# A change to a kernel

A Trainium2 kernel in raw Bass. Each change is traced through the code before it is run; then its result is given, and at the end why.

## The inputs

From the reference program:

~~~python
kernel_name = 'mk_gnn_resnorm_d4_gnn_r64_0a89d3'
~~~

The reference program's inputs, by name, type and shape:

~~~text
x: float32 [100000, 48]
src: int32 [25000]
dst: int32 [25000]
edge_attr_40: float32 [25000, 40]
edge_attr_48: float32 [25000, 48]
edge_weight: float32 [25000]
node_type_119: int32 [100000]
node_vec: float32 [100000]
L0_gnn_eps: float32 [1]
L1_gnn_W: float32 [48, 48]
L1_gnn_b: float32 [48]
L2_gnn_W: float32 [48, 48]
L2_gnn_b: float32 [48]
L3_gnn_W1: float32 [48, 40]
L3_gnn_b1: float32 [48]
L3_gnn_W2: float32 [48, 48]
L3_gnn_b2: float32 [48]
L3_gnn_emb: float32 [119, 32]
L3_gnn_adaptW: float32 [32, 32]
L3_gnn_gamma: float32 [48]
L3_gnn_beta: float32 [48]
~~~

## The kernel

This version passes the check below. Parts that the changes do not touch are left out, as marked.

~~~python
from contextlib import ExitStack, contextmanager
import concourse.bass as bass
from concourse import mybir
P = 128
D = 48
N = 100000
CN = 784
NP = P * CN
E = 25000
CE = 196
EP = P * CE
R = 28
H = 14
NBLK = CE // R
DBLK = CN // R
PER = DBLK // NBLK
XW = 52
RW = 98
A_DIM = 40
Z = 120
G = 32
EPS = 1e-5
SORT_C = 256
# ... lines 24 to 27 left out
I32 = mybir.dt.int32
# ... lines 29 to 31 left out
    def __init__(self, sem, step=1):
        self.sem, self.step, self.n, self.turn = sem, step, 0, 0
    def add(self):
        self.n += self.step
        return self.step
    def up(self, times=1):
        self.n += self.step * times
        return self.now()
    def now(self):
        return self.turn + self.n
def sort_turns():
    now, turns = 0, []
# ... lines 44 to 49 left out
        now = (now + min(m, 8)) % 2
    return turns, now
@contextmanager
def loop(eng, times, per):
    with eng.Fori(0, times) as i:
        before = {c: c.n for c in per}
        for c, k in per.items():
            c.turn = i * (k * c.step)
        yield i
        for c, k in per.items():
            assert c.n - before[c] == k * c.step, (c.sem, c.n - before[c], k * c.step)
            c.turn = 0
    for c, k in per.items():
        c.n = before[c] + times * k * c.step
def bass_gnn(nc, A, OUT):
    ALU, ACT, X = mybir.AluOpType, mybir.ActivationFunctionType, mybir.AxisListType.X
    ctx = ExitStack()
    with ctx:
        def sb(name, shape, dt=F32):
            return ctx.enter_context(nc.sbuf_tensor(name, shape, dt))
# ... lines 70 to 81 left out
        REC = dram("edge_records", [EP, RW])
        SRT = dram("sorted_src", [P * SORT_C + 2], I32)
        def blk(table, k, w=D):
            return table.rearrange("(p c) d -> p c d", p=P)[:, bass.ds(k * R, R), 0:w]
        MG = sb("MG", [P, 1 + CE, D])
        M = MG[:, 1:1 + CE, :]
        XS = sb("XS", [P, CE, D])
# ... lines 89 to 100 stand in the diff
        std = sb("std", [P, 2, R])
        c2s = sb("c2s", [P, 1])
        srs = sb("srs", [P, 2, R])
        deg = sb("deg", [P, CN])
        srcI = sb("srcI", [P, CE], I32)
        dstI = sb("dstI", [P, CE], I32)
        dstS = sb("dstS", [P, CE], I32)
        key = sb("key", [P, CE])
        keyn = sb("keyn", [P, CE])
        cont = sb("cont", [P, CE])
# ... lines 111 to 114 left out
        put = sb("put", [P, CE], I32)
# ... lines 116 to 128 left out
        w1b = sb("w1b", [97, 96])
        w2b = sb("w2b", [97, 96])
        wm1 = sb("wm1", [A_DIM, D])
# ... lines 132 to 148 stand in the diff
        ohp = gflat[:, 2000:2000 + 2 * P].bitcast(BF16).rearrange("p (h c) -> p h c", h=4)
# ... lines 150 to 155 stand in the diff
        ohd = sq[:, :, :, :].rearrange("p h c d -> p (h c d)")[:, 0:R * Z // 2].bitcast(BF16).rearrange(
# ... lines 157 to 162 stand in the diff
        h1T = doflat[0:D + 1, 512:1024]
        zT = doflat[0:Z, 1024:2048]
        ejs = [doflat[:, 2048 + 128 * k:2048 + 128 * k + 4 * G].rearrange("p (c g) -> p c g", g=G) for k in range(2)]
        prod = sq[:, 1, R - 4:R, 0:G]
        gsum = doflat[:, 2400:2400 + 4 * D].rearrange("p (c d) -> p c d", d=D)
        lg = sb("lg", [P, 4])
        iotaz = sb("iotaz", [P, Z], BF16)
        cib = sb("cib", [P, R])
        restT = sb("restT", [D + 1, P])
        ew = t1[:, :]
        psT = [ps("psT0"), ps("psT1")]
        psA, psB, psC, psG = ps("psA"), ps("psB"), ps("psC"), ps("psG")
# ... lines 175 to 181 stand in the diff
            "fill0", "fill1", "ring_free", "kept", "scanned", "xs_free", "sc0", "sc1", "stage_free",
            "rows_ready", "rows_new", "idx_ready", "s_done",
            "h_ready", "trans", "hT_ready", "mm", "mm_used", "ask_act", "act_done", "ask_pe", "pe_done",
            "mlp_ld", "mlp_free", "hots", "mlp_t", "mlp_a", "mlp_o", "mlp_g", "mlp_used",
            "rec_ready", "rec_st", "srt_ready", "srt_st", "srt_ld")}
        FROM_DMA = ("consts", "edges", "ea48", "xa_ld0", "xa_ld1", "ld0", "ld1", "st0", "st1",
                    "fill0", "fill1", "sc0", "sc1", "mlp_ld", "rec_st", "srt_st", "srt_ld")
        def views(*names):
            return [Count(S[n], 16 if n in FROM_DMA else 1) for n in names]
        block = ctx.enter_context(nc.Block())
        @block.sync
        def _(sp):
            consts, edges, ea48 = views("consts", "edges", "ea48")
            for to, of in ((srcI[:, :], A["src"][1:EP + 1]), (dstI[:, :], A["dst"][1:EP + 1]),
                           (t0[:, :].bitcast(I32), A["dst"][2:EP + 2]), (cnt[:, :].bitcast(I32), A["dst"][0:EP]),
                           (ew, A["ew"])):
                sp.dma_start(to, of.rearrange("(p c) -> p c", p=P)).then_inc(edges.sem, edges.add())
# ... lines 199 to 205 stand in the diff
            sp.dma_start(c2e[:, :], A["eps"].broadcast_to([P, 1])).then_inc(consts.sem, consts.add())
            sp.dma_start(M, A["ea48"].rearrange("(p c) d -> p c d", p=P)).then_inc(ea48.sem, ea48.add())
            ld, st = views("ld0", "ld1"), views("st0", "st1")
            xld = views("xa_ld0", "xa_ld1")
            col_ready, = views("col_ready")
            def xa_load(h, k):
                sp.dma_start(din[:, h, :], blk(A["xaux"], k, XW).rearrange("p c d -> p (c d)")).then_inc(xld[h].sem, xld[h].add())
            def xa_store(h, k):
                sp.wait_ge(col_ready.sem, col_ready.up())
                sp.dma_start(blk(XA, k, XW).rearrange("p c d -> p (c d)"), din[:, h, :]).then_inc(st[h].sem, st[h].add())
            xa_load(0, 0)
            xa_load(1, 1)
            with loop(sp, DBLK // 2 - 1, {xld[0]: 1, xld[1]: 1, st[0]: 1, st[1]: 1, col_ready: 2}) as i:
                for h in range(2):
                    xa_store(h, 2 * i + h)
                for h in range(2):
                    sp.wait_ge(st[h].sem, st[h].now())
                    xa_load(h, 2 * i + 2 + h)
            for h in range(2):
                xa_store(h, DBLK - 2 + h)
            for h in range(2):
                sp.wait_ge(st[h].sem, st[h].now())
            sp.sem_inc(S["xa_done"], 1)
            in_free, out_ready = views("in_free", "out_ready")
            def load(h, k, table, w):
                sp.wait_ge(in_free.sem, in_free.up())
                sp.dma_start(din[:, h, 0:R * w], blk(table, k, w).rearrange("p c d -> p (c d)")).then_inc(ld[h].sem, ld[h].add())
            def store(h, k, tables):
                sp.wait_ge(out_ready.sem, out_ready.up())
                for buf, table in tables:
                    sp.dma_start(blk(table, k), buf[:, h, :, :]).then_inc(st[h].sem, st[h].add())
            def dense(table, w, tables, before=None):
                if before:
                    before()
                for h in range(2):
                    load(h, h, table, w)
                with loop(sp, DBLK // 2 - 1, {ld[0]: 1, ld[1]: 1, in_free: 2, out_ready: 2,
                                              st[0]: len(tables), st[1]: len(tables)}) as i:
# ... lines 244 to 247 left out
                for h in range(2):
                    store(h, DBLK - 2 + h, tables)
                for h in range(2):
                    sp.wait_ge(st[h].sem, st[h].now())
                sp.sem_inc(S["short_done"], 1)
            dense(A["xaux"], XW, [(do, X1), (dy, Y1)])
            dense(X1, D, [(do, X2)])
            mld, mfree = views("mlp_ld", "mlp_free")
# ... lines 256 to 261 stand in the diff
            sp.dma_start(recv[:, :, D:RW], GX[:, :, :]).then_inc(rec_st.sem, rec_st.add())
            sp.wait_ge(rec_ready.sem, rec_ready.up())
            sp.dma_start(recv[:, :, 0:D], M).then_inc(rec_st.sem, rec_st.add())
            srt_ready, srt_st, srt_ld = views("srt_ready", "srt_st", "srt_ld")
            sp.wait_ge(srt_ready.sem, srt_ready.up())
            sp.dma_start(SRT[1:P * SORT_C + 1].rearrange("(p c) -> p c", p=P), vb[:, :].bitcast(I32)).then_inc(srt_st.sem, srt_st.add())
            sp.dma_start(SRT[0:1].rearrange("(p c) -> p c", p=1), zero1[0:1, 0:1].bitcast(I32)).then_inc(srt_st.sem, srt_st.add())
            sp.wait_ge(srt_st.sem, srt_st.now())
            for at, to in ((1, t0), (2, keyn), (0, cont)):
                sp.dma_start(to[:, :].bitcast(I32), SRT[at:at + EP].rearrange("(p c) -> p c", p=P)).then_inc(srt_ld.sem, srt_ld.add())
            s_done, = views("s_done")
            def scattered():
                sp.wait_ge(s_done.sem, s_done.up(2))
            dense(X2, D, [(do, X3), (do, X3C)], scattered)
            dense(X3C, D, [(do, OUT)])
            sp.wait_ge(s_done.sem, s_done.up(2))
        @block.gpsimd
        def _(pool):
            own, = views("pool")
            fill, sc = views("fill0", "fill1"), views("sc0", "sc1")
            ring_free, rows_ready = views("ring_free", "rows_ready")
            idx_ready, short_done, edges, rec_st = views("idx_ready", "short_done", "edges", "rec_st")
            last_row = pool.to_reg(NP - 1)
            def indices(h, c, of):
                nc.gpsimd.tensor_copy(idx[:, h, :], of[:, bass.ds(c * H, H)]).then_inc(own.sem, own.add())
                pool.wait_ge(own.sem, own.now())
                pool.sem_inc(S["pool_turns"], 1)
            def gather(table, w, of):
                with loop(pool, NBLK, {own: 2, ring_free: 2, fill[0]: H, fill[1]: H}) as i:
                    for h in range(2):
                        pool.wait_ge(ring_free.sem, ring_free.up())
                        indices(h, 2 * i + h, of)
                        for t in range(H):
                            pool.indirect_dma_start(
                                ring[:, h, t, 0:w], None, table,
                                bass.IndirectOffsetOnAxis(ap=idx[:, h, t:t + 1], axis=0)).then_inc(fill[h].sem, fill[h].add())
                for h in range(2):
                    pool.wait_ge(fill[h].sem, fill[h].now())
            def scatter_turn(table, c, h, first):
                pool.wait_ge(rows_ready.sem, rows_ready.up())
                indices(h, c, put)
                for t in range(H):
                    pool.indirect_dma_start(
                        table, bass.IndirectOffsetOnAxis(ap=idx[:, h, t:t + 1], axis=0),
                        stage[:, h, t, :], None, bounds_check=last_row, oob_is_err=False).then_inc(sc[h].sem, sc[h].add())
                    if t == H // 2 and not first:
                        pool.wait_ge(sc[1 - h].sem, sc[1 - h].now())
                        pool.sem_inc(S["stage_free"], 1)
            def scatter(table):
                scatter_turn(table, 0, 0, True)
                scatter_turn(table, 1, 1, False)
                with loop(pool, NBLK - 1, {own: 2, rows_ready: 2, sc[0]: H, sc[1]: H}) as i:
# ... lines 314 to 318 left out
            pool.wait_ge(edges.sem, edges.up(6))
            gather(A["xaux"], XW, srcI)
# ... lines 321 to 331 left out
            gather(REC, RW, dstI)
            pool.wait_ge(short_done.sem, short_done.up())
            scatter(X3)
            gather(X3, D, dstS)
            pool.wait_ge(short_done.sem, short_done.up())
            scatter(OUT)
        @block.scalar
# ... lines 339 to 358 stand in the diff
                for h, u in units:
                    act.wait_ge(centered.sem, centered.up())
                    nc.scalar.activation(sq[:, h, :, :], u, ACT.Square).then_inc(S["squared"], 1)
            def roots(units, scale=1.0 / D):
                for h, u in units:
                    act.wait_ge(var_ready.sem, var_ready.up())
                    nc.scalar.activation(std[:, h, :], var[:, h, :], ACT.Sqrt, bias=lneps[:, 0:1],
                                         scale=scale).then_inc(S["std_ready"], 1)
            def norm(units, scale=1.0 / D):
                squares(units)
                roots(units, scale)
            def evacuate(groups=range(4)):
                for g in groups:
                    w = 256 if g == 3 else 512
                    act.wait_ge(trans.sem, trans.up())
                    nc.scalar.activation(hT[0:96, g % 2, 0:w], psT[g % 2][0:96, 0:w], ACT.Copy
                                         ).then_inc(S["hT_ready"], 1)
            def to_stage(of, i):
                act.wait_ge(rows_new.sem, rows_new.up())
                for h in range(2):
                    act.wait_ge(stage_free.sem, stage_free.up())
                    nc.scalar.activation(stage[:, h, :, :], of[:, bass.ds((2 * i + h) * H, H), :], ACT.Copy
                                         ).then_inc(S["rows_ready"], 1)
            def function(of, what=ACT.Sqrt):
                act.wait_ge(ask.sem, ask.up())
                nc.scalar.activation(of, of, what).then_inc(S["act_done"], 1)
            pair = [(0, du[:, 0, :, :]), (1, du[:, 1, :, :])]
            with loop(act, NBLK, {own: 4, fill[0]: H, fill[1]: H}) as i:
                for h in range(2):
                    cols = bass.ds((2 * i + h) * H, H)
                    take(h, [(XS[:, cols, :], ring[:, h, :, 0:D]),
                             (zs[:, cols], ring[:, h, :, D + 1].bitcast(I32))])
            function(deg[:, :])
            with loop(act, NBLK, {own: 8, fill[0]: H, fill[1]: H, xs_free: 2, centered: PER + 1,
                                  var_ready: PER + 1, ask: 1}) as i:
                act.wait_ge(xs_free.sem, xs_free.up(2))
                for h in range(2):
                    cols = bass.ds((2 * i + h) * H, H)
                    take(h, [(XS[:, cols, :], ring[:, h, :, 0:D]),
                             (nv[:, cols], ring[:, h, :, D]),
                             (zd[:, cols], ring[:, h, :, D + 1].bitcast(I32)),
                             (dg[:, cols], ring[:, h, :, D + 3])])
                for _ in range(PER // 2):
                    norm(pair, c2s[:, 0:1])
                function(cib[:, :])
                norm([(0, su[:, :, :])])
            def short1(i, last=False):
                to_stage(M, i)
                for q in range(PER // 2):
                    ahead = not (last and q == PER // 2 - 1)
                    evacuate()
                    squares(pair)
                    if ahead:
                        evacuate((0, 1))
                    roots(pair)
# ... lines 414 to 416 left out
            with loop(act, NBLK - 1, {stage_free: 2, rows_new: 1, centered: PER, var_ready: PER, trans: 4 * PER}) as i:
                short1(i)
# ... lines 419 to 425 stand in the diff
                    act.wait_ge(mt.sem, mt.up())
                    nc.scalar.activation(eaT, psT[0][0:A_DIM, :], ACT.Copy).then_inc(S["mlp_a"], 1)
                operands()
                for g in range(R // 4):
                    act.wait_ge(mo.sem, mo.up())
                    nc.scalar.activation(ejs[g % 2], (psB, psC)[g % 2][:, 4 * G:8 * G].rearrange("p (c g) -> p c g", g=G),
                                         ACT.Copy).then_inc(S["mlp_a"], 1)
                    act.wait_ge(mt.sem, mt.up())
# ... lines 434 to 447 stand in the diff
                    take(h, [(XS[:, cols, :], ring[:, h, :, 0:D])])
# ... lines 449 to 467 stand in the diff
                to_stage(XS, i)
        @block.tensor
        def _(pe):
# ... lines 471 to 477 stand in the diff
                T.transpose(psG[0:D + 1, 0:P], tail[:, :], ident[:, :]).then_inc(S["pe_done"], 1)
            def flip_back(at):
                pe.wait_ge(ask.sem, ask.up())
                T.transpose(psG[:, P:P + D + 1], shT[:, at:at + P], ident[0:D + 1, 0:D + 1]).then_inc(S["pe_done"], 1)
            def product(blocks, weights):
# ... lines 483 to 493 left out
                for k in range(4 * len(blocks)):
                    g = k % 4
                    pe.wait_ge(hT_ready.sem, hT_ready.up())
                    pe.wait_ge(mm_used.sem, mm_used.up())
# ... lines 498 to 503 left out
            T.matmul(psG[0:Z, 0:G], embT[:, :], adT[:, :], start=True, stop=True).then_inc(S["pe_done"], 1)
# ... lines 505 to 516 left out
            with loop(pe, CE // 4 - 2, {hot: 4}) as i:
# ... lines 518 to 528 left out
            hots, mld, ma, mused = views("hots", "mlp_ld", "mlp_a", "mlp_used")
            with loop(pe, NBLK, {hots: 1, mld: 1, ma: 4 * R // 4, mused: R // 4}) as i:
# ... lines 531 to 541 left out
                pe.sem_inc(S["pe_turns"], 1)
                operands(0)
                for g in range(R // 4):
                    bank = (psB, psC)[g % 2]
                    pe.wait_ge(ma.sem, ma.up())
# ... lines 547 to 552 left out
                    pe.wait_ge(ma.sem, ma.up())
                    pe.sem_inc(S["pe_turns"], 1)
# ... lines 555 to 557 left out
                    pe.wait_ge(ma.sem, ma.up(2))
# ... lines 559 to 564 left out
            su_rows = su[:, :, :].rearrange("p c d -> p (c d)")
            def products(weights):
                with loop(pe, NBLK, {h_ready: 1, hT_ready: 4, mm_used: 4}) as i:
# ... lines 568 to 584 left out
        def _(dve):
            V = nc.vector
            own, = views("dve")
            def one(instruction):
                instruction.then_inc(own.sem, own.add())
                dve.wait_ge(own.sem, own.now())
            def along(t, w=D):
                return t.unsqueeze(2).broadcast_to([P, t.shape[1], w])
            def down(t, n=R):
                return t.unsqueeze(1).broadcast_to([P, n, t.shape[1]])
# ... lines 595 to 601 stand in the diff
                dve.wait_ge(act_done.sem, act_done.up())
            def ask_pe():
                dve.sem_inc(S["ask_pe"], 1)
                dve.wait_ge(pe_done.sem, pe_done.up())
# ... lines 606 to 613 stand in the diff
            dve.sem_inc(mm_used.sem, mm_used.up(4))
            dve.sem_inc(S["in_free"], 2)
            dve.wait_ge(pe_done.sem, pe_done.up())
            one(V.tensor_copy(eaw[:, :], psG[0:Z, 0:G]))
            def flipped(to, column):
                one(V.tensor_copy(tail[:, :], column.broadcast_to([P, D + 1])))
                ask_pe()
                one(V.tensor_copy(to[:, :], psG[0:D + 1, 0:P]))
            def order(key, after, before):
                V.tensor_tensor(end[:, :], key, after, ALU.not_equal).then_inc(own.sem, own.add())
                one(V.tensor_tensor(cont[:, :], key, before, ALU.is_equal))
                V.tensor_scalar(carry[:, 0:1], end[:, CE - 1:CE], -1.0, 1.0, ALU.mult, ALU.add).then_inc(own.sem, own.add())
                one(V.tensor_scalar(pre[:, :], key, key[:, 0:1], cont[:, 0:1], ALU.is_equal, ALU.mult))
# ... lines 627 to 633 left out
            dve.wait_ge(S["edges"], 16 * 6)
            V.tensor_copy(key[:, :], dstI[:, :]).then_inc(own.sem, own.add())
            V.tensor_copy(keyn[:, :], t0[:, :].bitcast(I32)).then_inc(own.sem, own.add())
            one(V.tensor_copy(dg[:, :], cnt[:, :].bitcast(I32)))
# ... lines 638 to 642 left out
            one(V.tensor_copy(keyn[:, :].bitcast(I32), tmpf))
            one(V.tensor_copy(parf, keyn[:, :].bitcast(I32)))
# ... lines 645 to 651 left out
            with loop(dve, CE // R, {counted: R}) as i:
                for t in range(R):
                    g = t % 4
                    dve.wait_ge(counted.sem, counted.up())
                    V.tensor_scalar(ohp[:, g, :], iota[:, 0:P], parf[:, bass.ds(i * R + t, 1)], None, ALU.is_equal)
                    V.tensor_scalar(ohc[:, g, :], iota[:, :], colf[:, bass.ds(i * R + t, 1)], None, ALU.is_equal
                                    ).then_inc(S["hot"], 1)
# ... lines 659 to 672 stand in the diff
                                  deg[:, bass.ds((2 * i + h) * R, R)]).then_inc(S["col_ready"], 1)
# ... lines 674 to 683 stand in the diff
            def counts(of):
                one(V.tensor_tensor_scan(cnt[:, :], cont[:, :], of, 0.0, ALU.mult, ALU.add))
            def carries(with_counts):
                V.memset(shT[:, 0:1], 0.0).then_inc(own.sem, own.add())
                V.tensor_copy(tail[:, 0:D], M[:, CE - 1, :]).then_inc(own.sem, own.add())
# ... lines 689 to 696 left out
            def carried(cols, mask=pre, n=R):
                one(V.tensor_tensor(su[:, :, :], along(mask[:, cols]), down(carry[:, 0:D]), ALU.mult))
                one(V.tensor_tensor(M[:, cols, :], M[:, cols, :], su[:, :, :], ALU.add))
            def norm(units, factor=None, free=False, stores=False, keep=None):
                for h, x, u, out in units:
                    V.tensor_reduce(mu[:, h, :], x, X, ALU.add).then_inc(own.sem, own.add())
                dve.wait_ge(own.sem, own.now())
                for h, x, u, out in units:
                    V.scalar_tensor_tensor(u, along(mu[:, h, :]), -1.0 / D, x, ALU.mult, ALU.add
                                           ).then_inc(S["centered"], 1)
                for h, x, u, out in units:
                    dve.wait_ge(squared.sem, squared.up())
                    if free:
                        dve.sem_inc(S["in_free"], 1)
                    V.tensor_reduce(var[:, h, :], sq[:, h, :, :], X, ALU.add).then_inc(S["var_ready"], 1)
                for h, x, u, out in units:
                    dve.wait_ge(std_ready.sem, std_ready.up())
                    V.reciprocal(srs[:, h, :], std[:, h, :]).then_inc(own.sem, own.add())
                    if keep:
                        V.tensor_copy(keep(h), var[:, h, :]).then_inc(own.sem, own.add())
                dve.wait_ge(own.sem, own.now())
                for h, x, u, out in units:
                    if stores:
                        dve.wait_ge(st[h].sem, st[h].now())
                    if factor is None:
                        V.tensor_tensor(out, u, along(srs[:, h, :]), ALU.mult).then_inc(own.sem, own.add())
                    else:
                        V.scalar_tensor_tensor(out, u, factor, along(srs[:, h, :]), ALU.mult, ALU.mult
                                               ).then_inc(own.sem, own.add())
                dve.wait_ge(own.sem, own.now())
            NORM1, NORM2 = 3, 6
            DU = [du[:, h, :, :] for h in range(2)]
            DO = [do[:, h, :, :] for h in range(2)]
            pair = [(h, DU[h], DU[h], DO[h]) for h in range(2)]
# ... lines 731 to 738 left out
            with loop(dve, NBLK, per) as i:
                for q in range(PER // 2):
# ... lines 741 to 743 left out
                    for h in range(2):
                        V.tensor_tensor(dy[:, h, :, :], DO[h], along(deg[:, bass.ds((PER * i + 2 * q + h) * R, R)]), ALU.mult
                                        ).then_inc(S["out_ready"], 1)
                        st[h].n += 32
                dve.wait_ge(kept.sem, kept.up(2))
                cols = bass.ds(i * R, R)
# ... lines 750 to 753 left out
                one(V.scalar_tensor_tensor(su[:, :, :], XS[:, cols, :], c2e[:, 0:1], M[:, cols, :], ALU.mult, ALU.add))
                norm([(0, su[:, :, :], su[:, :, :], XS[:, cols, :])])
                one(V.tensor_tensor(M[:, cols, :], XS[:, cols, :], along(cib[:, :]), ALU.mult))
                dve.sem_inc(S["rows_new"], 1)
            def taken(h, x):
                for g in range(4):
                    n = 4 if g == 3 else 8
                    dve.wait_ge(mm.sem, mm.up())
                    V.scalar_tensor_tensor(DU[h][:, 8 * g:8 * g + n, :],
                                           psO[g][:, 0:n * D].rearrange("p (c d) -> p c d", d=D), 0.0,
                                           x(g, n), ALU.max, ALU.add).then_inc(mm_used.sem, mm_used.add())
            with loop(dve, NBLK, {own: 2 * NORM2, mm: 16, mm_used: 16, ld[0]: 2, ld[1]: 2, st[0]: 2, st[1]: 2,
                                  squared: PER, std_ready: PER}) as i:
                for q in range(PER // 2):
# ... lines 768 to 770 left out
                    dve.wait_ge(mm_used.sem, mm_used.now())
                    dve.sem_inc(S["in_free"], 2)
                    norm(pair, stores=True)
                    for h in range(2):
                        st[h].n += 16
                    dve.sem_inc(S["out_ready"], 2)
            for h in range(2):
                dve.wait_ge(st[h].sem, st[h].now())
# ... lines 779 to 783 left out
            one(V.tensor_scalar(t1[:, :], t1[:, :], -3.14159265358979 / 6, 3.14159265358979 / 2, ALU.mult, ALU.add))
            ask_act()
            one(V.scalar_tensor_tensor(t1[:, :], t1[:, :], 1.0, t0[:, :], ALU.add, ALU.mult))
# ... lines 787 to 813 stand in the diff
                                        ejs[g % 2], ALU.mult))
                    one(V.tensor_reduce(lg[:, :], prod, X, ALU.add))
                    dve.wait_ge(mg.sem, mg.up())
                    one(V.tensor_tensor(gsum, (psG, psT[1])[g % 2][:, 0:4 * D].rearrange(
                        "p (c d) -> p c d", d=D), along(lg[:, :]), ALU.add))
                    dve.sem_inc(S["mlp_used"], 1)
# ... lines 820 to 825 stand in the diff
            carries(False)
            one(V.tensor_scalar(t0[:, :], cnt[:, :], 1.0, None, ALU.max))
            ask_act()
# ... lines 829 to 834 left out
            def update_by_product():
                with loop(dve, NBLK, {own: 2 + 1 + NORM1, mm: 4, mm_used: 4, squared: 1, std_ready: 1}) as i:
                    cols = bass.ds(i * R, R)
                    carried(cols)
                    one(V.tensor_tensor(su[:, :, :], M[:, cols, :], along(t0[:, cols]), ALU.mult))
                    dve.sem_inc(S["h_ready"], 1)
                    taken(0, lambda g, n: XS[:, bass.ds(i * R + 8 * g, n), :])
                    dve.wait_ge(mm_used.sem, mm_used.now())
                    norm([(0, DU[0], DU[0], XS[:, cols, :])])
                    dve.sem_inc(S["rows_new"], 1)
            update_by_product()
            one(V.tensor_tensor(M, XS[:, :, :], along(end[:, :]), ALU.mult))
            one(V.tensor_scalar(t0[:, :], end[:, :], -1.0, 1.0, ALU.mult, ALU.add))
            for f in range(D):
                V.tensor_tensor_scan(M[:, ::-1, f], t0[:, ::-1], M[:, ::-1, f], 0.0, ALU.mult, ALU.add).then_inc(own.sem, own.add())
            dve.wait_ge(own.sem, own.now())
            V.memset(shT[:, P:P + 1], 0.0).then_inc(own.sem, own.add())
            one(V.tensor_copy(tail[:, 0:D], M[:, 0, :]))
# ... lines 853 to 857 left out
            with loop(dve, NBLK, {own: 3}) as i:
                cols = bass.ds(i * R, R)
                carried(cols, suf)
                one(V.tensor_tensor(M[:, cols, :], M[:, cols, :], along(t1[:, cols]), ALU.mult))
            dve.sem_inc(S["rec_ready"], 1)
            one(V.tensor_copy(va[0:SORT_P, :], vb[0:SORT_P, :].bitcast(I32)))
            one(V.memset(vb[96:P, :], 3.4028234e38))
            one(V.tensor_scalar(vb[0:SORT_P, :], va[0:SORT_P, :], float(HALF_NODES), float(65536 - HALF_NODES),
                                ALU.is_ge, ALU.mult))
            one(V.scalar_tensor_tensor(va[0:SORT_P, :], va[0:SORT_P, :], 256.0, vb[0:SORT_P, :], ALU.add, ALU.add))
# ... lines 868 to 873 stand in the diff
                lo, hi = (now[0][:, :].rearrange("p (b two d) -> p b two d", two=2, d=d)[:, :, j, :] for j in range(2))
                a, b = (now[1][:, :].rearrange("p (b two d) -> p b two d", two=2, d=d)[:, :, j, :] for j in range(2))
# ... lines 876 to 878 left out
            def turned():
                dve.sem_inc(S["ask_pe"], 1)
                dve.wait_ge(pe_done.sem, pe_done.up())
                one(V.tensor_copy(now[1][:, :], psT[0][:, 0:SORT_C]))
# ... lines 883 to 886 left out
            for m in range(1, 16):
                if m >= 9:
                    one(V.tensor_scalar(now[0][:, :], now[0][:, :], psgn[:, m - 8:m - 7], None, ALU.mult))
                elif m == 8:
                    negate(7)
                    one(V.tensor_scalar(now[0][:, :], now[0][:, :], psgn[:, 0:1], None, ALU.mult))
# ... lines 893 to 903 left out
            assert now[0] is vb
# ... lines 905 to 907 left out
            one(V.tensor_scalar(dstI[:, :], t0[:, :].bitcast(I32), 0x7FFF, None, ALU.bitwise_and))
            for t in (t0, keyn, cont):
                V.tensor_scalar(t[:, :].bitcast(I32), t[:, :].bitcast(I32), 15, None, ALU.logical_shift_right).then_inc(own.sem, own.add())
            dve.wait_ge(own.sem, own.now())
            V.tensor_copy(key[:, :], t0[:, :].bitcast(I32)).then_inc(own.sem, own.add())
            V.tensor_copy(dg[:, :], keyn[:, :].bitcast(I32)).then_inc(own.sem, own.add())
            one(V.tensor_copy(cnt[:, :], cont[:, :].bitcast(I32)))
# ... lines 915 to 921 left out
            with loop(dve, NBLK, {own: 2 * (4 + NORM2), ld[0]: 2, ld[1]: 2, st[0]: 4, st[1]: 4,
                                  squared: PER, std_ready: PER}) as i:
                for q in range(PER // 2):
# ... lines 925 to 929 left out
                    norm(pair, stores=True, keep=lambda h: deg[:, bass.ds((PER * i + 2 * q + h) * R, R)])
                    for h in range(2):
                        st[h].n += 32
# ... lines 933 to 940 left out
            def short3(i):
                for h in range(2):
                    dve.wait_ge(ld[h].sem, ld[h].up())
                    V.tensor_tensor(DU[h], along(deg[:, bass.ds((2 * i + h) * R, R)]), down(rows[:, 1, :]), ALU.mult
                                    ).then_inc(own.sem, own.add())
                dve.wait_ge(own.sem, own.now())
                for h in range(2):
                    V.scalar_tensor_tensor(DU[h], DU[h], 1.0, wide(h, D), ALU.add, ALU.mult).then_inc(own.sem, own.add())
                dve.wait_ge(own.sem, own.now())
                dve.sem_inc(S["in_free"], 2)
                for h in range(2):
                    V.tensor_tensor(DU[h], DU[h], down(rows[:, 2, :]), ALU.add).then_inc(own.sem, own.add())
                dve.wait_ge(own.sem, own.now())
                norm(pair, stores=True)
# ... lines 955 to 985 stand in the diff
            one(V.tensor_scalar(t0[:, :], cnt[:, :], 1e-8, None, ALU.max))
            one(V.reciprocal(t0[:, :], t0[:, :]))
            with loop(dve, NBLK, {own: 2 + 2 + 3 + 2 * NORM1, squared: 2, std_ready: 2}) as i:
                cols = bass.ds(i * R, R)
                carried(cols)
                one(V.tensor_tensor(su[:, :, :], M[:, cols, :], along(t0[:, cols]), ALU.mult))
                one(V.tensor_tensor(su[:, :, :], su[:, :, :], XS[:, cols, :], ALU.add))
                norm([(0, su[:, :, :], su[:, :, :], su[:, :, :])])
                one(V.tensor_tensor(su[:, :, :], su[:, :, :], down(rows[:, 1, :]), ALU.mult))
                one(V.tensor_tensor(su[:, :, :], su[:, :, :], down(rows[:, 2, :]), ALU.add))
                one(V.tensor_tensor(su[:, :, :], su[:, :, :], XS[:, cols, :], ALU.add))
                norm([(0, su[:, :, :], su[:, :, :], XS[:, cols, :])])
                dve.sem_inc(S["rows_new"], 1)
def kernel(**inputs):
# ... lines 1000 to 1009 left out
    def edges(a):
# ... lines 1011 to 1023 left out
    psgn = np.ones((P, 8), f32)
    psgn[:, 0] = 1 - 2 * (place & 1)
    for m in range(9, 16):
        now = (place >> (m - 8)) & 1 if m < 15 else 0
# ... lines 1028 to 1052 left out
~~~

## The check

Each version is built for the chip and then run in the instruction-level simulator with its race detector on. The run must end, and the outputs must be finite and agree with the reference within bounds. A version can fail by a data race, a semaphore race, a deadlock, NaN or inf, wrong values, a read of memory that it has not written, or a refusal by the build. The simulator fills memory that was never written with NaN and refuses most reads of bytes that still belong to an earlier tile. The race detector takes semaphore waits and drains, with what follows from them, as order. Queue order serves between TensorE's matmuls and transposes, except in the row-tile case below; on another engine it does not order a compute instruction's write after an earlier compute instruction's read, whatever the distance. It also counts as data races, when nothing orders them, two engines on one PSUM bank and 32-partition quadrant, reads included; two matmuls from different row tiles of one tiling mode into one bank and quadrant; and two Pool instructions in which different Q7 cores both read or both write the same 16 partitions, the cores being counted from each operand's start partition. A wait on an engine's compute instruction covers its earlier compute instructions. Most reads of SBUF or PSUM bytes last written under another tensor's name are refused, padding included.

## Change 1, to the kernel above

~~~diff
--- before.py
+++ after.py
@@ -89,12 +89,13 @@
         GX = sb("GX", [P, CE, D + 2])
         ring = sb("ring", [P, 2, H, RW])
         idx = sb("idx", [P, 2, H], I32)
-        stage = sb("stage", [P, 2, H, D])
+        sumb = sb("sumb", [P, 2, D * (H + 1)])
         din = sb("din", [P, 2, R * XW])
         du = sb("du", [P, 2, R, D])
         sq = sb("sq", [P, 2, R, D])
         do = sb("do", [P, 2, R, D])
-        su = sb("su", [P, R, D])
+        sub = sb("sub", [P, 2, D * (H + 1)])
+        mask = sb("mask", [P, D, H + 1], BF16)
         hT = sb("hT", [97, 2, 512])
         mu = sb("mu", [P, 2, R])
         var = sb("var", [P, 2, R])
@@ -132,17 +133,18 @@
         bm1 = sb("bm1", [D, 1])
         wm2 = sb("wm2", [D + 1, D])
         embw = sb("embw", [Z, G])
-        embT = sb("embT", [G, Z])
-        adT = sb("adT", [G, G])
         eaw = sb("eaw", [Z, G])
         rows = sb("rows", [P, 3, D])
         c2e = sb("c2e", [P, 1])
         lneps = sb("lneps", [P, 1])
         psgn = sb("psgn", [P, 8])
-        pos = sb("pos", [P, SORT_C], I32)
         va = sb("va", [P, SORT_C])
         vb = sb("vb", [P, SORT_C])
         zero1 = sb("zero1", [P, 1])
+        stage = sumb[:, :, 0:H * D].rearrange("p h (c d) -> p h c d", d=D)
+        sums = sumb[:, :, :].rearrange("p h (d c) -> p h d c", d=D)
+        su = sub[:, :, :].rearrange("p h w -> p (h w)")[:, 0:R * D].rearrange("p (c d) -> p c d", d=D)
+        terms = sub[:, :, :].rearrange("p h (d c) -> p h d c", d=D)
         gflat = GX[:, :, :].rearrange("p c w -> p (c w)")
         iota = gflat[:, 0:CN // 2].bitcast(I16)
         ohc = gflat[:, 400:400 + 2 * CN].bitcast(BF16).rearrange("p (h c) -> p h c", h=4)
@@ -150,6 +152,8 @@
         colf = gflat[:, 2300:2300 + CE]
         parf = gflat[:, 2500:2500 + CE]
         tmpf = gflat[:, 2700:2700 + CE]
+        embT = gflat[0:G, 6000:6000 + Z]
+        adT = gflat[0:G, 6200:6200 + G]
         dy = gflat[:, 3000:3000 + 2 * R * D].rearrange("p (h c d) -> p h c d", h=2, d=D)
         ohs = du[:, :, :, :].rearrange("p h c d -> p (h c d)")[:, 0:R * Z // 2].bitcast(BF16).rearrange(
             "p (c z) -> p c z", z=Z)
@@ -157,6 +161,7 @@
             "p (c z) -> p c z", z=Z)
         zbs = du[:, :, :, :].rearrange("p h c d -> p (h c d)")[:, 1700:1700 + CE // 2].bitcast(BF16)
         zbd = du[:, :, :, :].rearrange("p h c d -> p (h c d)")[:, 1800:1800 + CE // 2].bitcast(BF16)
+        pos = din[:, 1, 0:SORT_C].bitcast(I32)
         ea = din[:, 0, 0:R * A_DIM].rearrange("p (c a) -> p c a", a=A_DIM)
         doflat = do[:, :, :, :].rearrange("p h c d -> p (h c d)")
         eaT = doflat[0:A_DIM, 0:512]
@@ -175,7 +180,7 @@
         psO = [ps("psO0"), ps("psO1"), psA, psB]
         S = {n: sem(n) for n in (
             "dve", "act", "pool",
-            "consts", "edges", "ea48", "init", "pool_turns", "pe_turns",
+            "consts", "edges", "ea48", "init", "spread", "returned", "pool_turns", "pe_turns",
             "hot", "counted", "deg_done", "col_ready", "xa_ld0", "xa_ld1", "xa_done",
             "ld0", "ld1", "in_free", "out_ready", "st0", "st1", "short_done",
             "centered", "squared", "var_ready", "std_ready",
@@ -199,7 +204,7 @@
             sp.dma_start(vb[0:SORT_P, :].bitcast(I32), A["src"][1:EP + 1].rearrange("(p c) -> p c", p=SORT_P)).then_inc(edges.sem, edges.add())
             for to, name in ((iota, "iota"), (iotaz[:], "iotaz"), (ident[:], "ident"), (identb[:], "identb"),
                              (w1b[:], "w1b"), (w2b[:], "w2b"), (wm1[:], "wm1"), (bm1[:], "bm1"), (wm2[:], "wm2"),
-                             (embw[:], "emb"), (embT[:], "embT"), (adT[:], "adT"), (psgn[:], "psgn"), (pos[:], "pos")):
+                             (embw[:], "emb"), (embT, "embT"), (adT, "adT"), (psgn[:], "psgn")):
                 sp.dma_start(to, A[name]).then_inc(consts.sem, consts.add())
             for j, name in enumerate(("b2", "gamma", "beta")):
                 sp.dma_start(rows[:, j, :], A[name].broadcast_to([P, D])).then_inc(consts.sem, consts.add())
@@ -256,6 +261,7 @@
             with loop(sp, NBLK, {mld: 1, mfree: 1}) as i:
                 sp.wait_ge(mfree.sem, mfree.up())
                 sp.dma_start(ea, A["ea40"].rearrange("(p c) a -> p c a", p=P)[:, bass.ds(i * R, R), :]).then_inc(mld.sem, mld.add())
+            sp.dma_start(pos, A["pos"]).then_inc(consts.sem, consts.add())
             rec_ready, rec_st = views("rec_ready", "rec_st")
             recv = REC.rearrange("(p c) w -> p c w", p=P)
             sp.wait_ge(rec_ready.sem, rec_ready.up())
@@ -339,20 +345,39 @@
         def _(act):
             own, = views("act")
             fill = views("fill0", "fill1")
+            spread, returned = views("spread", "returned")
             centered, var_ready, xs_free, rows_new, stage_free, scanned = views(
                 "centered", "var_ready", "xs_free", "rows_new", "stage_free", "scanned")
             trans, ask = views("trans", "ask_act")
             act.wait_ge(S["init"], 1)
-            act.wait_ge(S["consts"], 16 * 18)
+            act.wait_ge(S["consts"], 16 * 17)
             act.sem_inc(S["ring_free"], 2)
             act.sem_inc(S["stage_free"], 2)
-            def take(h, uses, also=None):
+            def before(c, h):
+                nc.scalar.activation(terms[:, h, :, 0:1], MG[:, bass.ds(c * H, 1), :].rearrange("p c d -> p d c"), ACT.Copy
+                                     ).then_inc(spread.sem, spread.add())
+                nc.scalar.activation(mask[:, :, 1:H + 1], cont[:, bass.ds(c * H, H)].unsqueeze(1).broadcast_to([P, D, H]),
+                                     ACT.Copy).then_inc(spread.sem, spread.add())
+            def take_terms(c, h, uses=()):
+                act.wait_ge(fill[h].sem, fill[h].up(H))
+                for to, of in uses:
+                    nc.scalar.activation(to, of, ACT.Copy).then_inc(own.sem, own.add())
+                nc.scalar.activation(terms[:, h, :, 1:H + 1], ring[:, h, :, 0:D].rearrange("p c d -> p d c"), ACT.Copy
+                                     ).then_inc(spread.sem, spread.add())
+                act.wait_ge(own.sem, own.now())
+                act.wait_ge(spread.sem, spread.now())
+                act.sem_inc(S["ring_free"], 1)
+                before(c, h)
+            def give_back(c, h):
+                act.wait_ge(scanned.sem, scanned.up())
+                nc.scalar.activation(M[:, bass.ds(c * H, H), :], sums[:, h, :, 1:H + 1].rearrange("p d c -> p c d"), ACT.Copy
+                                     ).then_inc(returned.sem, returned.add())
+                act.wait_ge(returned.sem, returned.now())
+            def take(h, uses):
                 act.wait_ge(fill[h].sem, fill[h].up(H))
                 for to, of in uses:
                     nc.scalar.activation(to, of, ACT.Copy).then_inc(own.sem, own.add())
                 act.wait_ge(own.sem, own.now())
-                if also:
-                    act.wait_ge(also.sem, also.up())
                 act.sem_inc(S["ring_free"], 1)
                 act.sem_inc(S["kept"], 1)
             def squares(units):
@@ -419,7 +444,9 @@
             short1(NBLK - 1, True)
             function(t1[:, :], ACT.Sin)
             mt, mo = views("mlp_t", "mlp_o")
-            with loop(act, NBLK, {mt: 3 * R // 4, mo: R // 4}) as i:
+            with loop(act, NBLK, {mt: 3 * R // 4, mo: R // 4, fill[0]: H, fill[1]: H, spread: 6, scanned: 2,
+                                  returned: 2}) as i:
+                take_terms(2 * i, 0)
                 def operands():
                     act.wait_ge(mt.sem, mt.up())
                     nc.scalar.activation(zT, psO[0][0:Z, :].bitcast(BF16), ACT.Copy).then_inc(S["mlp_a"], 1)
@@ -434,14 +461,16 @@
                     nc.scalar.activation(h1T[0:D, :], psA[0:D, :], ACT.Silu, bias=bm1[:, 0:1]).then_inc(S["mlp_a"], 1)
                     if g + 1 < R // 4:
                         operands()
+                    if g == 2:
+                        give_back(2 * i, 0)
+                        take_terms(2 * i + 1, 1)
+                give_back(2 * i + 1, 1)
             function(t0[:, :])
             function(t1[:, :])
             with loop(act, NBLK, {stage_free: 2, rows_new: 1, centered: 1, var_ready: 1, trans: 4}) as i:
                 evacuate()
                 norm(pair[:1])
                 to_stage(XS, i)
-            for h in range(2):
-                fill[h].n += 16 * CE // 2
             with loop(act, NBLK, {own: 2, fill[0]: H, fill[1]: H, centered: PER, var_ready: PER}) as i:
                 for h in range(2):
                     cols = bass.ds((2 * i + h) * H, H)
@@ -449,19 +478,26 @@
                 for _ in range(PER // 2):
                     norm(pair)
             function(deg[:, :])
-            with loop(act, NBLK, {own: 4, scanned: 2, fill[0]: H, fill[1]: H, centered: 2, var_ready: 2}) as i:
+            with loop(act, NBLK, {own: 4, scanned: 2, spread: 6, returned: 2, fill[0]: H, fill[1]: H,
+                                  centered: 2, var_ready: 2}) as i:
                 for h in range(2):
                     cols = bass.ds((2 * i + h) * H, H)
-                    take(h, [(GX[:, cols, 0:D + 1], ring[:, h, :, D:RW - 1]),
-                             (dstS[:, cols], ring[:, h, :, RW - 1].bitcast(I32))], scanned)
-                norm(pair)
+                    take_terms(2 * i + h, h, [(GX[:, cols, 0:D + 1], ring[:, h, :, D:RW - 1]),
+                                              (dstS[:, cols], ring[:, h, :, RW - 1].bitcast(I32))])
+                    if h == 0:
+                        norm(pair)
+                    give_back(2 * i + h, h)
             function(t0[:, :])
             with loop(act, NBLK, {stage_free: 2, rows_new: 1, centered: 1, var_ready: 1, trans: 4}) as i:
                 evacuate()
                 norm(pair[:1])
                 to_stage(XS, i)
-            with loop(act, NBLK, {centered: 2, var_ready: 2}) as i:
-                norm(pair)
+            with loop(act, NBLK, {scanned: 2, spread: 4, returned: 2, centered: 2, var_ready: 2}) as i:
+                for h in range(2):
+                    before(2 * i + h, h)
+                    if h == 0:
+                        norm(pair)
+                    give_back(2 * i + h, h)
             with loop(act, NBLK, {stage_free: 2, rows_new: 1, centered: 2, var_ready: 2}) as i:
                 norm([(0, su[:, :, :])])
                 norm([(0, su[:, :, :])])
@@ -471,7 +507,7 @@
             T = nc.tensor
             hot, ask, h_ready, hT_ready, mm_used = views("hot", "ask_pe", "h_ready", "hT_ready", "mm_used")
             ld = views("ld0", "ld1")
-            pe.wait_ge(S["consts"], 16 * 18)
+            pe.wait_ge(S["consts"], 16 * 17)
             pe.wait_ge(S["init"], 1)
             def flip():
                 pe.wait_ge(ask.sem, ask.up())
@@ -595,7 +631,7 @@
             act_done, pe_done = views("act_done", "pe_done")
             ld, st, xld = views("ld0", "ld1"), views("st0", "st1"), views("xa_ld0", "xa_ld1")
             squared, std_ready, kept, mm, counted = views("squared", "std_ready", "kept", "mm", "counted")
-            mm_used, = views("mm_used")
+            mm_used, spread, returned = views("mm_used", "spread", "returned")
             fill = views("fill0", "fill1")
             def ask_act():
                 dve.sem_inc(S["ask_act"], 1)
@@ -606,8 +642,9 @@
             V.memset(hT[:, :, :], 1.0).then_inc(own.sem, own.add())
             V.memset(lneps[:, :], EPS).then_inc(own.sem, own.add())
             V.memset(zero1[:, :], 0.0).then_inc(own.sem, own.add())
+            V.memset(mask[:, :, 0:1], 0.0).then_inc(own.sem, own.add())
             V.memset(MG[:, 0:1, :], 0.0).then_inc(own.sem, own.add())
-            dve.wait_ge(S["consts"], 16 * 18)
+            dve.wait_ge(S["consts"], 16 * 17)
             one(V.tensor_scalar(c2e[:, :], c2e[:, :], 2.0, None, ALU.add))
             one(V.tensor_scalar(rows[:, 0, :], rows[:, 0, :], 0.0, None, ALU.max))
             dve.sem_inc(S["init"], 1)
@@ -659,14 +696,17 @@
             dve.wait_ge(counted.sem, counted.up(4))
             V.tensor_copy(deg[:, 0:CN // 2], psA[:, 0:CN // 2]).then_inc(own.sem, own.add())
             one(V.tensor_copy(deg[:, CN // 2:CN], psB[:, 0:CN // 2]))
-            def scans(c, of):
-                cols = bass.ds(c * H, H)
-                for f in range(D):
-                    V.tensor_tensor_scan(M[:, cols, f], cont[:, cols], of(f), MG[:, bass.ds(c * H, 1), f],
-                                            ALU.mult, ALU.add).then_inc(own.sem, own.add())
-                dve.wait_ge(own.sem, own.now())
+            mask_row, terms_row, sums_row = (t.rearrange("p d c -> p (d c)") for t in (
+                mask[:, :, :], terms[:, :, :, :].rearrange("p h d c -> p (h d) c"),
+                sums[:, :, :, :].rearrange("p h d c -> p (h d) c")))
+            def scan(h):
+                part = slice(h * D * (H + 1), (h + 1) * D * (H + 1))
+                return V.tensor_tensor_scan(sums_row[:, part], mask_row, terms_row[:, part], 0.0, ALU.mult, ALU.add)
+            def summed(h, parts=3):
+                dve.wait_ge(spread.sem, spread.up(parts))
+                scan(h).then_inc(S["scanned"], 1)
             dve.wait_ge(S["ea48"], 16)
-            with loop(dve, DBLK // 2, {own: 2 + D, xld[0]: 1, xld[1]: 1, kept: 1, st[0]: 1, st[1]: 1}) as i:
+            with loop(dve, DBLK // 2, {own: 6, xld[0]: 1, xld[1]: 1, kept: 1, st[0]: 1, st[1]: 1}) as i:
                 for h in range(2):
                     dve.wait_ge(xld[h].sem, xld[h].up())
                     V.tensor_copy(din[:, h, :].rearrange("p (c w) -> p c w", w=XW)[:, :, D + 3],
@@ -674,10 +714,15 @@
                     st[h].n += 16
                 dve.wait_ge(kept.sem, kept.up())
                 cols = bass.ds(i * H, H)
-                one(V.tensor_tensor(M[:, cols, :], M[:, cols, :], XS[:, cols, :], ALU.add))
+                V.tensor_tensor(terms[:, 0, :, 1:H + 1].rearrange("p d c -> p c d"), M[:, cols, :], XS[:, cols, :], ALU.add
+                                ).then_inc(own.sem, own.add())
+                V.tensor_copy(mask[:, :, 1:H + 1], cont[:, cols].unsqueeze(1).broadcast_to([P, D, H])
+                              ).then_inc(own.sem, own.add())
+                one(V.tensor_copy(terms[:, 0, :, 0:1], MG[:, bass.ds(i * H, 1), :].rearrange("p c d -> p d c")))
+                one(V.tensor_scalar(terms[:, 0, :, 1:H + 1], terms[:, 0, :, 1:H + 1], 0.0, None, ALU.max))
+                one(scan(0))
                 dve.sem_inc(S["xs_free"], 1)
-                one(V.tensor_scalar(M[:, cols, :], M[:, cols, :], 0.0, None, ALU.max))
-                scans(i, lambda f: M[:, cols, f])
+                one(V.tensor_copy(M[:, cols, :], sums[:, 0, :, 1:H + 1].rearrange("p d c -> p c d")))
             one(V.tensor_scalar(deg[:, :], deg[:, :], 1.0, None, ALU.max))
             ask_act()
             one(V.reciprocal(deg[:, :], deg[:, :]))
@@ -787,27 +832,15 @@
             one(V.tensor_tensor(t1[:, :], t1[:, :], nv[:, :], ALU.mult))
             dve.sem_inc(S["mlp_free"], 1)
             dve.sem_inc(S["mlp_used"], 2)
-            for h in range(2):
-                fill[h].n = 2 * CE // 2 * 16
             ma, mg = views("mlp_a", "mlp_g")
-            steps = [(h, f) for h in range(2) for f in range(D)]
-            with loop(dve, NBLK, {own: 2 * D + 2 + 4 * R // 4, ma: 4 * R // 4, mg: R // 4, fill[0]: H, fill[1]: H}) as i:
+            with loop(dve, NBLK, {own: 2 + 4 * R // 4, ma: 4 * R // 4, mg: R // 4, spread: 6}) as i:
                 cols = bass.ds(i * R, R)
                 V.tensor_tensor(ohs, down(iotaz[:, :]), along(zbs[:, cols], Z), ALU.is_equal).then_inc(own.sem, own.add())
                 one(V.tensor_tensor(ohd, down(iotaz[:, :]), along(zbd[:, cols], Z), ALU.is_equal))
                 dve.sem_inc(S["hots"], 1)
                 for g in range(R // 4):
-                    for h, f in steps[14 * g:14 * g + 14]:
-                        half = bass.ds((2 * i + h) * H, H)
-                        if f == 0:
-                            dve.wait_ge(own.sem, own.now())
-                            dve.wait_ge(fill[h].sem, fill[h].up(H))
-                        V.tensor_tensor_scan(M[:, half, f], cont[:, half], ring[:, h, :, f],
-                                             MG[:, bass.ds((2 * i + h) * H, 1), f], ALU.mult, ALU.add
-                                             ).then_inc(own.sem, own.add())
-                        if f == D - 1:
-                            dve.wait_ge(own.sem, own.now())
-                            dve.sem_inc(S["ring_free"], 1)
+                    if g in (0, 4):
+                        summed(g // 4)
                     c4 = bass.ds(i * R + 4 * g, 4)
                     dve.wait_ge(ma.sem, ma.up(3 if g == 0 else 4))
                     one(V.tensor_tensor(prod, (psB, psC)[g % 2][:, 0:4 * G].rearrange("p (c g) -> p c g", g=G),
@@ -820,6 +853,7 @@
                     one(V.tensor_tensor(GX[:, c4, 0:D], gsum, along(t1[:, c4]), ALU.mult))
                 ma.n += 1
                 dve.sem_inc(S["mlp_free"], 1)
+            dve.wait_ge(returned.sem, returned.up(2 * NBLK))
             V.tensor_copy(GX[:, :, D], nv[:, :]).then_inc(own.sem, own.add())
             one(V.tensor_copy(GX[:, :, D + 1].bitcast(I32), dstI[:, :]))
             dve.sem_inc(S["rec_ready"], 1)
@@ -868,6 +902,7 @@
             vi = vb[0:SORT_P, :].bitcast(I32)
             one(V.tensor_copy(vi, va[0:SORT_P, :]))
             one(V.tensor_scalar(vi, vi, 15, None, ALU.logical_shift_left))
+            dve.wait_ge(S["consts"], 16 * 18)
             one(V.tensor_tensor(vi, vi, pos[0:SORT_P, :], ALU.bitwise_or))
             now = [vb, va]
             def compare(d):
@@ -955,31 +990,30 @@
                 for h in range(2):
                     st[h].n += 16
                 dve.sem_inc(S["out_ready"], 2)
-            for h in range(2):
-                fill[h].n = 4 * CE // 2 * 16
             short = {ld[0]: 1, ld[1]: 1, st[0]: 1, st[1]: 1, squared: 2, std_ready: 2}
-            with loop(dve, NBLK, {own: 2 * D + NORM2 + 6, fill[0]: H, fill[1]: H, **short}) as i:
-                for h in range(2):
-                    dve.wait_ge(fill[h].sem, fill[h].up(H))
-                    scans(2 * i + h, lambda f: ring[:, h, :, f])
-                    dve.sem_inc(S["scanned"], 1)
+            with loop(dve, NBLK, {own: NORM2 + 6, spread: 6, **short}) as i:
+                summed(0)
                 short3(i)
-            dve.wait_ge(kept.sem, kept.up(2 * CE // H))
+                summed(1)
+            dve.wait_ge(returned.sem, returned.up(2 * NBLK))
+            dve.wait_ge(kept.sem, kept.up(CE // H))
             carries(True)
             one(V.tensor_copy(t0[:, :], cnt[:, :]))
             ask_act()
             one(V.reciprocal(t0[:, :], t0[:, :]))
             update_by_product()
             for h in range(2):
-                assert fill[h].n == 5 * CE // 2 * 16
-            with loop(dve, NBLK, {own: 2 + 2 * D + NORM2 + 6, fill[0]: H, fill[1]: H, **short}) as i:
+                fill[h].n = 5 * CE // 2 * 16
+            with loop(dve, NBLK, {own: 2 + NORM2 + 6, fill[0]: H, fill[1]: H, spread: 4, **short}) as i:
                 for h in range(2):
                     dve.wait_ge(fill[h].sem, fill[h].up(H))
-                    cols = bass.ds((2 * i + h) * H, H)
-                    one(V.tensor_tensor(M[:, cols, :], ring[:, h, :, 0:D], GX[:, cols, 0:D], ALU.mult))
+                    one(V.tensor_tensor(terms[:, h, :, 1:H + 1].rearrange("p d c -> p c d"), ring[:, h, :, 0:D],
+                                        GX[:, bass.ds((2 * i + h) * H, H), 0:D], ALU.mult))
                     dve.sem_inc(S["ring_free"], 1)
-                    scans(2 * i + h, lambda f: M[:, cols, f])
-                short3(i + NBLK)
+                    summed(h, 2)
+                    if h == 0:
+                        short3(i + NBLK)
+            dve.wait_ge(returned.sem, returned.up(2 * NBLK))
             one(V.tensor_copy(nv[:, :], GX[:, :, D]))
             counts(nv[:, :])
             carries(True)
~~~

### Trace

Step 1. Hunks, in order.
- Buffers: `stage` becomes a view of `sumb` [P,2,720], shared with `sums`. `su` becomes a view of `sub` [P,2,720], shared with `terms`. `mask` is new, bf16 [P,48,15].
- `embT`, `adT` move into GX at 6000 and 6200. `pos` moves to `din` half 1.
- Semaphores `spread` and `returned` are added.
- sync: 13 const loads instead of 14; the `pos` load comes after the MLP loop.
- ACT: `before`, `take_terms`, `give_back`; consts wait is 17; `take` loses `also`. The MLP, REC and final loops change.
- PE: consts wait is 17.
- DVE: mask memset, one flat `scan` per half block, changed first loop, MLP, sort wait, REC and final loops.

Step 2. Space and placement. Removed: su 5376, stage 5376, embT 480, adT 128, pos 1024, which is 12384 bytes. Added: 5760 + 5760 + 1440 = 12960. Growth is 576 bytes per partition; the total cannot be formed. GX has 196*50 = 9800 words. `dy` ends at 3000+2688 = 5688, so 6000..6120 and 6200..6232 touch no other printed view. The early matmul reads them after the consts wait, DVE waits `pe_done`, and only then do the MLP writes to GX come. Same tensor name, same partitions 0..31.

Step 3. Consts. 13 names + 3 `rows` + `c2e` = 17, and `pos` is the 18th. Could the 18th meet a 17-wait? `pos` is issued after `mfree` waits, which need DVE, ACT and PE long past that wait. The sort waits `16 * 18`, the full total.

Step 4. `pos` in `din[:, 1]`. Earlier users are the second dense pass; DVE signals `mlp_free` after it, with PE's reads covered through `mm`. `ea` is 1120 words of half 0 only. Could the third dense load overwrite `pos` before the sort reads it? That load sits on sync behind `sp.wait_ge(srt_ready.sem, ...)`, raised after the sort. No.

Step 5. The flat scan. In a row of 15, position 0 has mask 0, so the state becomes `terms[...,0]`, the previous M column (or the zero column of MG). Positions 1..14 multiply by `cont` and add the value. This equals the old 48 scans, whose initial value was that column. `part` is 0:720 or 720:1440; all 15 columns are written, column 0 of `mask` by the memset before `init`. Operands are SBUF and start at partition 0; the output is fp32.

Step 6. First DVE loop, 14 trips. `own`: add, mask copy, column copy, max, scan, M copy = 6, as declared. Column 0 is not clipped, as the old carry was not. Each write of `terms`, `mask` or `sums` follows a `one` that covers the previous trip's readers. `xs_free` is raised after the wait covering the XS read.

Step 7. MLP loop, 7 trips. ACT per trip: spread 3+3, returned 2, scanned 2, fill 14 each; DVE spread 6, own 2+28. Deadlock? ACT runs `take_terms(2i,0)` first, giving spread 3; DVE at g=0 gets it and raises scanned. DVE waits `ma` at 3, 7, 11, 15, 19, ... ; ACT at g=2 has already run `operands()` for g=3, then `give_back` needs only the first scan, then half 1 needs fill[1]. DVE's g=3 needs ACT's next `ejs`, after that. At g=4 spread 6 is present. The final `give_back` needs that scan. No cycle.

Ordering: `mask` is rewritten only after `scanned` of the previous half. `sums[h]` is rewritten by DVE only after ACT waited `returned` and then raised `spread`. `before` reads the carry column after `act.wait_ge(returned.sem, returned.now())`. `ring_free` is raised after the waits that cover the ring reads.

Does ACT's write of M follow its own `to_stage(M)` read, which has no own wait? DVE waits `squared`, a later ACT instruction, and ACT's `roots` wait `var_ready`, so a wait closes it.

Step 8. `stage` against `sums`. Could a scatter DMA still read `stage` when a scan writes `sums`? Each scan waits `spread` (in the last phase DVE also waits `fill`), which in MLP and REC follows a `fill` of a gather issued on Pool after the preceding scatters. The tail of `scatter` is left out (314 to 318), but sync waits `s_done.up(2)` before reading X2, a completion signal, and the gathers read scattered tables. In reverse, `to_stage` writes come after `give_back`'s wait and a `rows_new` wait.

Step 9. `su` against `terms`. MLP ends with `dve.wait_ge(returned.sem, returned.up(2 * NBLK))` before `carries` and `update_by_product`, the latter of which writes `su`; REC has the same line. In the last phase ACT's first `before` writes `terms[:,0,:,0:1]` with no wait of its own. Preceding on ACT is `to_stage(XS, 6)`, waiting the last `rows_new`, which DVE raises after its `su` use and after `mm`, so PE's reads are covered too.

Step 10. REC loop. ACT now reads `cont`, which the sort rebuilds. Is the DVE rebuild earlier? The `order` call falls in left-out lines 915 to 921 or nearby, but the inputs are complete at 914. ACT's preceding XS loop waits `centered` from the DVE loop at 922, and a wait on an engine's compute instruction covers its earlier compute instructions. Counts: own 4, spread 6, returned 2, scanned 2; DVE own is NORM2+6. Order: scan 0, short3 with ACT's `norm(pair)`, scan 1, consistent on both sides. `kept`: only the XS loop adds now, 7*2 = 14 = CE//H, as waited.

Step 11. Final loop. DVE fill base 5*98*16: five gathers precede X3. Spread is 2 per half, 4 per trip. DVE overwrites `terms[0]` in trip i+1 after its own scan of trip i: queue order alone would not serve, but `short3`'s own waits follow that scan. For `terms[1]`, the `one` on half 0 of the next trip follows the earlier scan. Trip 0, 3 and 6 behave alike. ACT: `before(0)`, `norm`, `give_back`, `before(1)`, `give_back`; DVE raises scanned before it needs squares. No cycle. The closing `returned` wait reaches 42 in total, matching 3*14.

Step 12. Shapes. `give_back` moves [P,14,48] to [P,14,48]; `take_terms` [P,48,14] both sides; the column copy is [P,48,1]. Three dimensions at most, partition in dim 0.

Step 13. Weighing. No fault was found. The riskiest new access is ACT's unguarded `before` write to bytes shared with `su`; it is closed by `act.wait_ge(rows_new.sem, rows_new.up())` in the preceding `to_stage`. The remainder is risk in left-out lines and the 576 bytes. The forecast is a pass.

Verdict before the run: it passes the check (chance of passing: 80 in 100).

### Result

The version passed the check.

## Why change 1 passed

A near version deadlocked:

~~~text
DeadlockException: Deadlock detected!
simulate(): machine quiescent with 14 timeline(s) still parked — deadlock:
  The program has branches, so an instruction said to be still to come may never run.
  Core 0: DVE is stuck at I-5699 (Memset, kernel.py:732): kept (Sem132) is 42 and must be >= 56. Everything found on this core that adds to it has run; ACT I-2327 (EventSemaphore, just before kernel.py:386) is the last in program order.
  Core 0: PE is stuck at I-3321 (Matmult, kernel.py:514): ask_pe (Sem149) is 23 and must be >= 24. DVE I-5703 (EventSemaphore, just before kernel.py:736) would add 1, but comes 3 instructions after I-5699, where DVE is stuck; 3 more instructions would add to it.
[cut]
~~~

From that version to this one:

~~~diff
--- before.py
+++ after.py
@@ -720,7 +720,7 @@
                               ).then_inc(own.sem, own.add())
                 one(V.tensor_copy(terms[:, 0, :, 0:1], MG[:, bass.ds(i * H, 1), :].rearrange("p c d -> p d c")))
-                dve.sem_inc(S["xs_free"], 1)
                 one(V.tensor_scalar(terms[:, 0, :, 1:H + 1], terms[:, 0, :, 1:H + 1], 0.0, None, ALU.max))
                 one(scan(0))
+                dve.sem_inc(S["xs_free"], 1)
                 one(V.tensor_copy(M[:, cols, :], sums[:, 0, :, 1:H + 1].rearrange("p d c -> p c d")))
             one(V.tensor_scalar(deg[:, :], deg[:, :], 1.0, None, ALU.max))
@@ -997,5 +997,5 @@
                 summed(1)
             dve.wait_ge(returned.sem, returned.up(2 * NBLK))
-            dve.wait_ge(kept.sem, kept.up(2 * CE // H))
+            dve.wait_ge(kept.sem, kept.up(CE // H))
             carries(True)
             one(V.tensor_copy(t0[:, :], cnt[:, :]))
~~~

The easiest place to break is the `kept` balance. Only `take` runs `act.sem_inc(S["kept"], 1)`. The change adds `take_terms` to the MLP loop, which did not run `take`, and puts it in place of `take` in the REC loop. It has no such line, so REC no longer adds 14.

The remaining adders are three ACT loops using `take`, each 7 trips of 2: 14 + 14 + 14 = 42. DVE consumes 14 in its first loop (14 trips of one) and 14 through `kept.up(2)` over 7 trips. That leaves 14, and `kept.up(CE // H)`, with 196 // 14 = 14, asks for exactly 42.

The near version kept `kept.up(2 * CE // H)`, that is 28 + 28 = 56. Its message says so: `kept` "is 42 and must be >= 56", and everything that adds to it has run. DVE stops there, so PE waits for `ask_pe` 24, which `carries(True)` would have led to.

What the removed increments once told DVE, that ACT had finished its REC copies, is now told by `returned.up(2 * NBLK)`. ACT waits its `own` in `take_terms` before `give_back`.

The rule comes from the code and the message: a wait's target must not exceed the sum of all increments. The other shown difference, the place of `xs_free`, does not enter the count: the earlier place already follows a wait covering the XS read.

On a chip. No chip run of this version is shown, and a pass in the simulator leaves that open.

The trace in hindsight. The forecast was right. Step 10 decided it: "7*2 = 14 = CE//H, as waited" matches the 42 in the message. Its "only the XS loop adds now" holds for that phase; two earlier `take` loops add 28, consumed earlier.

Step 8 is false three times. "Each scan waits `spread`": the first DVE loop runs `one(scan(0))` with no `spread` wait, before any scatter. "the gathers read scattered tables": `gather(REC, RW, dstI)` reads REC, filled by sync DMAs through `recv`. "`to_stage` writes come after `give_back`'s wait": `to_stage(M, i)` in `short1` runs before any `give_back`, so there `give_back`'s wait does not order it after DVE's reads of `sums`; the `rows_new` wait does.

Step 8 also leaned on left-out `scatter` and Pool lines, and step 10 on the unseen rebuild of `cont`. The clean run found no race there in the simulator. Step 13 named the `before` write as riskiest; the near version failed on `kept`.

To carry over. When a helper that raises a semaphore is replaced in some loops by one that does not, recount that semaphore's increments over the whole program and compare the running total with every later wait on it.
